# A change to a kernel

A Trainium2 kernel in raw Bass. Each change is traced through the code before it is run; then its result is given, and at the end why.

## The inputs

From the reference program:

~~~python
kernel_name = 'mk_cond_seq_d1_seqx_r8_391b67'
~~~

The reference program's inputs, by name, type and shape:

~~~text
x: float32 [128, 32, 128]
cond_1024: float32 [128, 128]
L0_cond_W_ada: float32 [128, 768]
L0_cond_b_ada: float32 [768]
L0_cond_Wq: float32 [128, 128]
L0_cond_bq: float32 [128]
L0_cond_Wk: float32 [128, 128]
L0_cond_bk: float32 [128]
L0_cond_Wv: float32 [128, 128]
L0_cond_bv: float32 [128]
L0_cond_Wo: float32 [128, 128]
L0_cond_bo: float32 [128]
L0_cond_W1: float32 [128, 512]
L0_cond_b1: float32 [512]
L0_cond_W2: float32 [512, 128]
L0_cond_b2: float32 [128]
~~~

## The kernel

This version passes the check below. Parts that the changes do not touch are left out, as marked.

~~~python
from contextlib import ExitStack
import concourse.bass as bass
from concourse import mybir
F32 = mybir.dt.float32
ALU = mybir.AluOpType
ACT = mybir.ActivationFunctionType
AX = mybir.AxisListType
class Step:
    def __init__(self, pair, parity):
        self.pair, self.parity = pair, parity
        self.t = pair * 2 + parity
    def plus(self, d):
        parity = (self.parity + d) % 2
        return Step(self.pair + (self.parity + d - parity) // 2, parity)
def dit_block(nc, x, cond, W_ada, b_ada, Wq, bq, Wk, bk, Wv, bv, Wo, bo, W1, b1, W2, b2, out):
    B, N, D = x.shape
    P = 128
    HD = 8
    H = D // HD
    Q4 = 4
    HQ = H // Q4
    FF = W1.shape[1]
    FC = FF // P
    GROUPS = B // Q4
    SB = 4
    T = SB * P
    NS = GROUPS // SB
    BS = SB * Q4
# ... lines 29 to 35 stand in the diff
        def sb(name, shape):
            return ctx.enter_context(nc.sbuf_tensor(name, shape, F32))
        def pb(name):
            return ctx.enter_context(nc.psum_tensor(name, [P, T], F32))
        def sem(name):
            return ctx.enter_context(nc.semaphore(name))
        x_sb = sb("x_sb", [P, NS * T])
        wada_sb = sb("wada_sb", [P, 6 * D])
        cond_sb = sb("cond_sb", [B, D])
        condT = sb("condT", [D, B])
# ... lines 46 to 54 stand in the diff
        bn = sb("bn", [P, GROUPS, 6])
        mean = [sb(f"mean{i}", [P, GROUPS]) for i in (1, 2)]
        rstd = [sb(f"rstd{i}", [P, GROUPS]) for i in (1, 2)]
        ln_dif, ln_m2, ln_sq, ln_var = (sb(n, [P, GROUPS]) for n in ("ln_dif", "ln_m2", "ln_sq", "ln_var"))
# ... lines 59 to 65 stand in the diff
        vexp = [sb(f"vexp{i}", [P, BS, Q4, HQ, VW]) for i in range(2)]
        smax = [sb(f"smax{i}", [P, H]) for i in range(2)]
        sdif = [sb(f"sdif{i}", [P, H * N]) for i in range(2)]
        prob = [sb(f"prob{i}", [P, H * N]) for i in range(2)]
        probT = [sb(f"probT{i}", [P, H * N]) for i in range(2)]
        rsum = [sb(f"rsum{i}", [P, H]) for i in range(2)]
        attn = [sb(f"attn{i}", [P, SB, D]) for i in range(2)]
        attnT = sb("attnT", [P, T])
        zT = sb("zT", [D, T])
        hid = sb("hid", [P, FC, T])
        ps_s = [pb("ps_s0"), pb("ps_s1")]
# ... lines 77 to 89 stand in the diff
        (q_ps, k_ps, v_ps, q_ready, k_ready, v_ready, vx_ready, vexp_ready) = map(sem, (
            "q_ps", "k_ps", "v_ps", "q_ready", "k_ready", "v_ready", "vx_ready", "vexp_ready"))
        kexp_in = [sem(f"kexp_in{i}") for i in range(2)]
        (s_ps, max_ready, dif_ready, prob_ready, probT_ps, probT_ready, o_ps, rsum_ready, attn_ready) = map(sem, (
            "s_ps", "max_ready", "dif_ready", "prob_ready", "probT_ps", "probT_ready", "o_ps", "rsum_ready",
            "attn_ready"))
        (attnT_ps, attnT_ready, wo_ps, z_ready, zT_ps, x2_ready) = map(sem, (
            "attnT_ps", "attnT_ready", "wo_ps", "z_ready", "zT_ps", "x2_ready"))
        (ff_ps, hid_ready, w2_ps, z2_ready, z2T_ps, y_ready, y_out) = map(sem, (
            "ff_ps", "hid_ready", "w2_ps", "z2_ready", "z2T_ps", "y_ready", "y_out"))
        def tokens(t):
            return x_sb[:, bass.ds(t * T, T)]
        def ada(r, t):
            return adaT[:, r, bass.ds(t * BS, BS)].unsqueeze(2).to_broadcast([D, BS, N])
        def per_batch(ap):
            return ap.rearrange("p (b q) -> p b q", q=N)
        def per_group(stat, t):
            return stat[:, bass.ds(t * SB, SB)].unsqueeze(2).to_broadcast([P, SB, D])
        SHIFT1, SCALE1, GATE1, SHIFT2, SCALE2, GATE2 = range(6)
        block = ctx.enter_context(nc.Block())
        def both_phases_loop(eng, body):
            body(Step(0, 0), True, False)
            with eng.Fori(0, (NS - 2) // 2) as i:
                body(Step(i, 1), False, False)
                body(Step(i + 1, 0), False, False)
# ... lines 115 to 142 stand in the diff
            with sp.Fori(0, NS) as t:
                sp.wait_ge(y_ready, t + 1 + FREE)
                sp.dma_start(out[bass.ds(t * BS, BS)].rearrange("(g b) q d -> (b q) g d", g=SB),
                             tokens(t).rearrange("p (g d) -> p g d", g=SB)).then_inc(y_out, 16)
# ... lines 147 to 169 stand in the diff
                nc.gpsimd.tensor_tensor(xn3, x3, per_group(mean[ln], s.t), ALU.subtract).then_inc(xn_sub, 1)
                pool.wait_ge(xn_sub, s.t + 1 + n)
                pool.wait_ge(consts_ready, 1)
                nc.gpsimd.tensor_tensor(xn3, xn3, per_group(rstd[ln], s.t), ALU.mult).then_inc(xn_ready, 1)
            def shift(s, ln):
                n = ln * NS
                pool.wait_ge(h_scaled, s.t + 1 + n)
                pool.wait_ge(consts_ready, 1)
                h = per_batch(hT[s.parity][:, :])
                nc.gpsimd.tensor_tensor(h, h, ada(SHIFT2 if ln else SHIFT1, s.t), ALU.add).then_inc(h_ready, 1)
# ... lines 180 to 192 stand in the diff
            for p in range(2):
# ... lines 194 to 231 stand in the diff
        def _(pe):
            for done in (attnT_ps, wo_ps, zT_ps, w2_ps, z2T_ps):
# ... lines 234 to 240 stand in the diff
                last.then_inc(xnT_ps, 1)
            def project(s, w, bank, done):
                nc.tensor.matmul(bank[:, :], w[:, :], hT[s.parity][:, :], start=True, stop=True).then_inc(done, 1)
            def scores(s, j):
                for b in range(Q4):
                    q = slice(j * P + b * N, j * P + (b + 1) * N)
                    last = nc.tensor.matmul(ps_s[j % 2][b * N:(b + 1) * N, :], qT[s.parity][:, q],
                                            kexp[s.parity][:, :, q], start=True, stop=True)
                last.then_inc(s_ps, 1)
            def prob_transposes(j):
                for g in range(HQ):
                    c = slice(g * P, (g + 1) * P)
                    last = nc.tensor.transpose(ps_p[j % 2][:, c], prob[j % 2][:, c], ident[:, :])
                last.then_inc(probT_ps, 1)
            def values(s, j):
                for b in range(Q4):
                    for g in range(HQ):
                        o = g * Q4 * VW
                        last = nc.tensor.matmul(ps_o[j % 2][b * N:(b + 1) * N, o:o + Q4 * VW],
                                                probT[j % 2][:, g * P + b * N:g * P + (b + 1) * N],
# ... lines 261 to 276 stand in the diff
            project(Step(0, 0), wq_sb, ps_m[0], q_ps)
# ... lines 278 to 298 stand in the diff
                        else:
                            pe.wait_ge(x2_ready, s.t - 1 + FREE)
                        xn_transposes(s.plus(1), 0)
                    if j == 1 and not final:
                        pe.wait_ge(h_scaled, s.t + 2)
                        project(s.plus(1), wq_sb, ps_m[0], q_ps)
                    if j == 2 and not final:
                        pe.wait_ge(q_ready, s.t + 2)
# ... lines 307 to 337 stand in the diff
            def out_project(s):
                pe.wait_ge(attnT_ready, s.t + 1)
                nc.tensor.matmul(ps_m[1][:, :], wo_sb[:, :], attnT[:, :], start=True, stop=True).then_inc(wo_ps, 1)
            def branch_transposes(s, v_read):
                pe.wait_ge(v_ready, v_read)
                pe.wait_ge(z_ready, s.t + 1 + FREE)
# ... lines 344 to 390 stand in the diff
        def _(act):
            act.dma_start(wada_sb[:, :], W_ada).then_inc(w_ada_in, 16)
            act.dma_start(cond_sb[:, :], cond).then_inc(w_ada_in, 16)
            for dst, src in ((wk_sb, Wk), (wq_sb, Wq), (wv_in, Wv)):
                act.dma_start(dst[:, :], src).then_inc(w_qkv_in, 16)
            act.dma_start(wo_sb[:, :], Wo).then_inc(w_late_in, 16)
# ... lines 397 to 417 stand in the diff
                if not early:
                    act.wait_ge(o_ps, s.t * SB - SB)
                rows = slice(h4 * N, (h4 + 1) * N)
                nc.scalar.activation(vexp[s.parity][rows, :, h4, :, 0:HD],
                                     vx[rows, :].rearrange("k (b g d) -> k b g d", b=BS, g=HQ),
# ... lines 423 to 428 stand in the diff
            def take_probT(n, j, early=False):
                act.wait_ge(probT_ps, n + 1)
# ... lines 431 to 449 stand in the diff
                    if j == 1 and not final:
# ... lines 451 to 478 stand in the diff
            steps = [0]
            def ln_link(instruction):
                steps[0] += 1
                instruction.then_inc(ln_step, 1)
                dve.wait_ge(ln_step, steps[0])
            def group_stats(t, j):
                nc.vector.bn_stats(bn[:, bass.ds(t * SB + j, 1), :],
                                   x_sb[:, bass.ds(t * T + j * D, D)]).then_inc(bn_done, 1)
            def combine(ln, c0, c1):
                c = slice(c0, c1)
                me, m2e, mo, m2o = (bn[:, c, i] for i in (1, 2, 4, 5))
                nc.vector.tensor_tensor(mean[ln][:, c], me, mo, ALU.add).then_inc(ln_step, 1)
                nc.vector.tensor_tensor(ln_dif[:, c], me, mo, ALU.subtract).then_inc(ln_step, 1)
                steps[0] += 2
                ln_link(nc.vector.tensor_tensor(ln_m2[:, c], m2e, m2o, ALU.add))
                nc.vector.tensor_scalar(mean[ln][:, c], mean[ln][:, c], 0.5, None, ALU.mult).then_inc(ln_step, 1)
                nc.vector.scalar_tensor_tensor(ln_sq[:, c], ln_dif[:, c], 0.25, ln_dif[:, c], ALU.mult,
                                               ALU.mult).then_inc(ln_step, 1)
                steps[0] += 2
                ln_link(nc.vector.tensor_scalar(ln_m2[:, c], ln_m2[:, c], 1.0 / D, EPS, ALU.mult, ALU.add))
                nc.vector.tensor_tensor(ln_var[:, c], ln_m2[:, c], ln_sq[:, c], ALU.add).then_inc(ln_ready, 1)
# ... lines 500 to 515 stand in the diff
                dve.wait_ge(s_ps, n + 1)
                if not early:
                    dve.wait_ge(dif_ready, n - 1)
                nc.vector.tensor_reduce(smax[j % 2][:, :], heads, axis=AX.X, op=ALU.max).then_inc(max_ready, 1)
                dve.wait_ge(max_ready, n + 1)
                if not early:
                    dve.wait_ge(prob_ready, n - 1)
                nc.vector.tensor_tensor(sdif[j % 2][:, :].rearrange("p (h k) -> p h k", h=H), heads,
                                        smax[j % 2][:, :].unsqueeze(2).to_broadcast([P, H, N]),
                                        ALU.subtract).then_inc(dif_ready, 1)
            def normalize_heads(s, j, n, early):
                heads = ps_o[j % 2][:, 0:H * VW].rearrange("p (h w) -> p h w", w=VW)
                dve.wait_ge(o_ps, n + 1)
                if not early:
                    dve.wait_ge(attn_ready, n - 1)
                nc.vector.reciprocal(rsum[j % 2][:, :].unsqueeze(2), heads[:, :, HD:VW]).then_inc(rsum_ready, 1)
                dve.wait_ge(rsum_ready, n + 1)
                if j == 0 and not early:
                    dve.wait_ge(attnT_ps, s.t - 1 + FREE)
                nc.vector.tensor_tensor(attn[s.parity][:, j, :].rearrange("p (h d) -> p h d", d=HD),
                                        heads[:, :, 0:HD], rsum[j % 2][:, :].unsqueeze(2).to_broadcast([P, H, HD]),
                                        ALU.mult).then_inc(attn_ready, 1)
            def gate(s, r, bias, bank, ps_done, zT_read, done):
                dve.wait_ge(ps_done, s.t + 1 + FREE)
                dve.wait_ge(zT_read, s.t + FREE)
                nc.vector.scalar_tensor_tensor(per_batch(zT[:, :]), per_batch(bank[:, :]), biasT[:, bias:bias + 1],
                                               ada(r, s.t), ALU.add, ALU.mult).then_inc(done, 1)
# ... lines 543 to 621 stand in the diff
_INS = ['x', 'cond_1024', 'L0_cond_W_ada', 'L0_cond_b_ada', 'L0_cond_Wq', 'L0_cond_bq', 'L0_cond_Wk', 'L0_cond_bk',
        'L0_cond_Wv', 'L0_cond_bv', 'L0_cond_Wo', 'L0_cond_bo', 'L0_cond_W1', 'L0_cond_b1', 'L0_cond_W2',
        'L0_cond_b2']
def kernel(**inputs):
# ... lines 626 to 640 left out
~~~

## The check

Each version is built for the chip and then run in the instruction-level simulator with its race detector on. The run must end, and the outputs must be finite and agree with the reference within bounds. A version can fail by a data race, a semaphore race, a deadlock, NaN or inf, wrong values, a read of memory that it has not written, or a refusal by the build. The simulator fills memory that was never written with NaN and refuses most reads of bytes that still belong to an earlier tile.

## Change 1, to the kernel above

~~~diff
--- before.py
+++ after.py
@@ -29,7 +29,7 @@
     VW = HD + 1
     EPS = 1e-05
     SCALE = float(1.0 / (HD ** 0.5))
-    KINC = 16 * H
+    KINC = 16 * HQ
     FREE = 1
     assert N == 32 and D == P and B % (Q4 * SB) == 0 and NS % 2 == 0
     with ExitStack() as ctx:
@@ -46,9 +46,12 @@
         wq_sb, wk_sb, wv_in, wv_sb, wo_sb = (sb(n, [P, D]) for n in ("wq_sb", "wk_sb", "wv_in", "wv_sb", "wo_sb"))
         w1_sb = sb("w1_sb", [P, FF])
         w2_sb = sb("w2_sb", [P, FC * D])
-        bias_rows = sb("bias_rows", [P, P])
-        biasT = sb("biasT", [P, 15])
-        ADA_B, Q_B, K_B, O_B, F2_B, F1_B, V_B = 0, 6, 7, 8, 9, 10, 14
+        bias_rows = [sb(f"bias_rows{i}", [P, P]) for i in range(2)]
+        NB0, NB1 = 9, 2 + FC
+        biasT = sb("biasT", [P, NB0 + NB1])
+        ADA_B, Q_B, K_B, V_B, O_B, F2_B, F1_B = 0, 6, 7, 8, NB0, NB0 + 1, NB0 + 2
+        kmask = sb("kmask", [P, Q4])
+        kbias = sb("kbias", [P, Q4])
         adaT = sb("adaT", [D, 6, B])
         ident = sb("ident", [P, P])
         minus_half = sb("minus_half", [P, GROUPS])
@@ -59,7 +62,7 @@
         xn = [sb(f"xn{i}", [P, T]) for i in range(2)]
         hT = [sb(f"hT{i}", [D, T]) for i in range(2)]
         qT = [sb(f"qT{i}", [P, T]) for i in range(2)]
-        kT = [sb(f"kT{i}", [P, T]) for i in range(2)]
+        kTm = sb("kTm", [P, Q4, T])
         vT = sb("vT", [P, T])
         vx = sb("vx", [P, T])
         kexp = [sb(f"kexp{i}", [P, H, T]) for i in range(2)]
@@ -77,13 +80,14 @@
         ps_p = [pb("ps_p0"), pb("ps_p1")]
         ps_o = [pb("ps_o0"), pb("ps_o1")]
         ps_m = [pb("ps_m0"), pb("ps_m1")]
-        ps_ff = [ps_s[0], ps_s[1], ps_m[1], ps_o[1]]
+        ps_ff = [ps_s[0], ps_s[1], ps_o[1], ps_p[1]]
         x_in = [sem(f"x_in{t}") for t in range(NS)]
-        (w_ada_in, w_qkv_in, w_late_in, rows_in) = map(sem, ("w_ada_in", "w_qkv_in", "w_late_in", "rows_in"))
+        (w_ada_in, w_qkv_in, w_late_in) = map(sem, ("w_ada_in", "w_qkv_in", "w_late_in"))
+        rows_in = [sem(f"rows_in{i}") for i in range(2)]
         (rows_zero, id_zero, id_ready, consts_ready, kexp_zero, vexp_zero, vexp_ones, wv_ready) = map(sem, (
             "rows_zero", "id_zero", "id_ready", "consts_ready", "kexp_zero", "vexp_zero", "vexp_ones", "wv_ready"))
-        (setupT_ready, setupT_copied, ada_ps, ada_ready) = map(sem, (
-            "setupT_ready", "setupT_copied", "ada_ps", "ada_ready"))
+        (setupT_ready, setupT_copied, ada_ps, ada_ready, kmask_ready, kbias_ready, table_loaded) = map(sem, (
+            "setupT_ready", "setupT_copied", "ada_ps", "ada_ready", "kmask_ready", "kbias_ready", "table_loaded"))
         (bn_done, ln_step, ln_ready, rstd_ready, xn_sub, xn_ready) = map(sem, (
             "bn_done", "ln_step", "ln_ready", "rstd_ready", "xn_sub", "xn_ready"))
         (xnT_ps, h_scaled, h_ready) = map(sem, ("xnT_ps", "h_scaled", "h_ready"))
@@ -115,28 +119,36 @@
             body(Step(NS // 2 - 1, 1), False, True)
         @block.sync
         def _(sp):
-            for t in range(NS):
+            def load_x(t):
                 sp.dma_start(x_sb[:, t * T:(t + 1) * T].rearrange("p (g d) -> p g d", g=SB),
                              x[t * BS:(t + 1) * BS].rearrange("(g b) q d -> (b q) g d", g=SB)).then_inc(x_in[t], 16)
-                if t == 0:
-                    sp.wait_ge(rows_zero, 1)
-                    rows = [(b_ada, ADA_B, 6), (bq, Q_B, 1), (bk, K_B, 1), (bo, O_B, 1), (b2, F2_B, 1), (b1, F1_B, FC)]
-                    for src, r, n in rows:
-                        sp.dma_start(bias_rows[r:r + n, :], src.rearrange("(r p) -> r p", p=P)).then_inc(rows_in, 16)
-                    sp.dma_start(bias_rows[V_B:V_B + 1, :].rearrange("o (h g d) -> o h g d", h=Q4, g=HQ),
-                                 bv.rearrange("(o g h d) -> o h g d", o=1, g=HQ, h=Q4)).then_inc(rows_in, 16)
-            def expand_k(s):
-                sp.wait_ge(k_ready, s.t + 1)
-                sp.wait_ge(s_ps, s.t * SB - SB)
-                for h in range(H):
-                    rows = slice(h * HD, (h + 1) * HD)
-                    sp.dma_start(kexp[s.parity][rows, h, :], kT[s.parity][rows, :]).then_inc(kexp_in[s.parity], 16)
+            def load_row(i, src, r, n):
+                sp.dma_start(bias_rows[i][r:r + n, :], src.rearrange("(r p) -> r p", p=P)).then_inc(rows_in[i], 16)
+            load_x(0)
+            sp.wait_ge(rows_zero, 2)
+            load_row(0, b_ada, ADA_B, 6)
+            load_row(0, bk, K_B, 1)
+            load_row(0, bq, Q_B, 1)
+            sp.dma_start(bias_rows[0][V_B:V_B + 1, :].rearrange("o (h g d) -> o h g d", h=Q4, g=HQ),
+                         bv.rearrange("(o g h d) -> o h g d", o=1, g=HQ, h=Q4)).then_inc(rows_in[0], 16)
+            load_x(1)
+            load_x(2)
+            load_row(1, bo, 0, 1)
+            load_row(1, b2, 1, 1)
+            load_row(1, b1, 2, FC)
+            for t in range(3, NS):
+                load_x(t)
+            def expand_k(s, early=False):
+                sp.wait_ge(k_ready, s.t * Q4 + Q4)
+                if not early:
+                    sp.wait_ge(s_ps, s.t * SB - SB)
+                for g in range(HQ):
+                    rows = slice(g * Q4 * HD, (g + 1) * Q4 * HD)
+                    sp.dma_start(kexp[s.parity][rows, g * Q4:(g + 1) * Q4, :],
+                                 kTm[rows, :, :]).then_inc(kexp_in[s.parity], 16)
             for t in range(2):
-                sp.wait_ge(kexp_zero, t + 2)
-                sp.wait_ge(k_ready, t + 1)
-                for h in range(H):
-                    rows = slice(h * HD, (h + 1) * HD)
-                    sp.dma_start(kexp[t][rows, h, :], kT[t][rows, :]).then_inc(kexp_in[t], 16)
+                sp.wait_ge(kexp_zero, 2 * t + 2)
+                expand_k(Step(0, t), True)
             with sp.Fori(1, NS // 2) as i:
                 expand_k(Step(i, 0))
                 expand_k(Step(i, 1))
@@ -147,23 +159,21 @@
             sp.wait_ge(y_out, 16 * NS)
         @block.gpsimd
         def _(pool):
-            pool.memset(bias_rows[:, :], 0.0).then_inc(rows_zero, 1)
+            for i in range(2):
+                pool.memset(bias_rows[i][:, :], 0.0).then_inc(rows_zero, 1)
             pool.memset(ident[:, :], 0.0).then_inc(id_zero, 1)
             pool.memset(minus_half[:, :], -0.5).then_inc(consts_ready, 1)
             pool.wait_ge(id_zero, 1)
             pool.affine_select(out=ident[:, :], in_=ident[:, :], compare_op=ALU.not_equal, fill=1.0, base=0,
                                pattern=[[-1, P]], channel_multiplier=1).then_inc(id_ready, 1)
-            pool.wait_ge(w_qkv_in, 48)
-            pool.tensor_copy(wv_sb[:, :].rearrange("p (h g d) -> p h g d", h=Q4, g=HQ),
-                             wv_in[:, :].rearrange("p (g h d) -> p h g d", h=Q4, g=HQ)).then_inc(wv_ready, 1)
-            pool.memset(kexp[0][:, H // 2:H, :], 0.0).then_inc(kexp_zero, 1)
             def rstd_of(ln, c0, c1, count):
                 pool.wait_ge(ln_ready, count)
                 pool.tensor_tensor(rstd[ln][:, c0:c1], ln_var[:, c0:c1], minus_half[:, c0:c1],
                                    ALU.pow).then_inc(rstd_ready, 1)
-            def normalize(s, ln):
+            def normalize(s, ln, unused=False):
                 n = ln * NS
-                pool.wait_ge(xnT_ps, s.t - 1 + n)
+                if not unused:
+                    pool.wait_ge(xnT_ps, s.t - 1 + n)
                 pool.wait_ge(consts_ready, 1)
                 x3 = tokens(s.t).rearrange("p (g d) -> p g d", g=SB)
                 xn3 = xn[s.parity][:, :].rearrange("p (g d) -> p g d", g=SB)
@@ -180,13 +190,15 @@
             pool.wait_ge(consts_ready, 1)
             rstd_of(0, 0, SB, 1)
             pool.wait_ge(rstd_ready, 1)
-            x3 = tokens(0).rearrange("p (g d) -> p g d", g=SB)
-            xn3 = xn[0][:, :].rearrange("p (g d) -> p g d", g=SB)
-            nc.gpsimd.tensor_tensor(xn3, x3, per_group(mean[0], 0), ALU.subtract).then_inc(xn_sub, 1)
-            pool.wait_ge(xn_sub, 1)
-            nc.gpsimd.tensor_tensor(xn3, xn3, per_group(rstd[0], 0), ALU.mult).then_inc(xn_ready, 1)
+            normalize(Step(0, 0), 0, True)
+            pool.wait_ge(w_qkv_in, 48)
+            pool.tensor_copy(wv_sb[:, :].rearrange("p (h g d) -> p h g d", h=Q4, g=HQ),
+                             wv_in[:, :].rearrange("p (g h d) -> p h g d", h=Q4, g=HQ)).then_inc(wv_ready, 1)
             shift(Step(0, 0), 0)
-            rstd_of(0, SB, GROUPS, 2)
+            pool.memset(kexp[0][:, H // 2:H, :], 0.0).then_inc(kexp_zero, 1)
+            rstd_of(0, SB, 2 * SB, 2)
+            pool.wait_ge(rstd_ready, 2)
+            normalize(Step(0, 1), 0, True)
             for p in range(2):
                 pool.memset(vexp[p][:, :, :, :, :], 0.0).then_inc(vexp_zero, 1)
             pool.wait_ge(vexp_zero, 2)
@@ -194,38 +206,33 @@
                 for h4 in range(Q4):
                     pool.memset(vexp[p][32 * h4:32 * h4 + 32, :, h4, :, HD:VW], 1.0).then_inc(vexp_ones, 1)
             pool.wait_ge(vexp_ones, 2 * Q4)
-            pool.wait_ge(rstd_ready, 2)
-            x3 = tokens(1).rearrange("p (g d) -> p g d", g=SB)
-            xn3 = xn[1][:, :].rearrange("p (g d) -> p g d", g=SB)
-            nc.gpsimd.tensor_tensor(xn3, x3, per_group(mean[0], 1), ALU.subtract).then_inc(xn_sub, 1)
-            pool.wait_ge(xn_sub, 2)
-            nc.gpsimd.tensor_tensor(xn3, xn3, per_group(rstd[0], 1), ALU.mult).then_inc(xn_ready, 1)
-            pool.memset(kexp[1][:, :, :], 0.0).then_inc(kexp_zero, 1)
+            shift(Step(0, 1), 0)
+            rstd_of(0, 2 * SB, 3 * SB, 3)
+            pool.wait_ge(rstd_ready, 3)
             normalize(Step(1, 0), 0)
-            with pool.Fori(0, (NS - 4) // 2 + 0) as i:
-                for d in (1, 2):
-                    s = Step(i, 0).plus(d)
-                    shift(s, 0)
-                    normalize(s.plus(2), 0)
-            shift(Step(NS // 2 - 2, 1), 0)
-            normalize(Step(NS // 2 - 1, 1), 0)
+            rstd_of(0, 3 * SB, GROUPS, 4)
+            pool.wait_ge(rstd_ready, 4)
+            normalize(Step(1, 1), 0)
+            with pool.Fori(1, NS // 2 - 1) as i:
+                for parity in range(2):
+                    shift(Step(i, parity), 0)
+                    normalize(Step(i + 1, parity), 0)
             shift(Step(NS // 2 - 1, 0), 0)
             shift(Step(NS // 2 - 1, 1), 0)
-            rstd_of(1, 0, (NS - 2) * SB, 3)
-            pool.wait_ge(rstd_ready, 3)
+            rstd_of(1, 0, (NS - 2) * SB, 5)
+            pool.wait_ge(rstd_ready, 5)
             normalize(Step(0, 0), 1)
             normalize(Step(0, 1), 1)
             shift(Step(0, 0), 1)
-            rstd_of(1, (NS - 2) * SB, GROUPS, 4)
-            pool.wait_ge(rstd_ready, 4)
             normalize(Step(1, 0), 1)
-            with pool.Fori(0, (NS - 4) // 2) as i:
-                for d in (1, 2):
-                    s = Step(i, 0).plus(d)
-                    shift(s, 1)
-                    normalize(s.plus(2), 1)
-            shift(Step(NS // 2 - 2, 1), 1)
-            normalize(Step(NS // 2 - 1, 1), 1)
+            shift(Step(0, 1), 1)
+            rstd_of(1, (NS - 2) * SB, GROUPS, 6)
+            pool.wait_ge(rstd_ready, 6)
+            normalize(Step(1, 1), 1)
+            with pool.Fori(1, NS // 2 - 1) as i:
+                for parity in range(2):
+                    shift(Step(i, parity), 1)
+                    normalize(Step(i + 1, parity), 1)
             shift(Step(NS // 2 - 1, 0), 1)
             shift(Step(NS // 2 - 1, 1), 1)
         @block.tensor
@@ -234,7 +241,7 @@
                 pe.sem_inc(done, FREE)
             def xn_transposes(s, ln):
                 pe.wait_ge(xn_ready, s.t + 1 + ln * NS)
-                bank = ps_p[s.parity] if ln else ps_m[0]
+                bank = ps_p[0] if ln else ps_m[0]
                 for j in range(SB):
                     last = nc.tensor.transpose(bank[:, j * P:(j + 1) * P], xn[s.parity][:, j * P:(j + 1) * P],
                                                ident[:, :])
@@ -261,16 +268,22 @@
                                                 vexp[s.parity][:, j * Q4 + b, :, g, :], start=True, stop=True)
                 last.then_inc(o_ps, 1)
             pe.wait_ge(id_ready, 1)
-            pe.wait_ge(rows_in, 16 * 7)
-            nc.tensor.transpose(ps_m[0][:, 0:P], bias_rows[:, :], ident[:, :]).then_inc(setupT_ready, 1)
             pe.wait_ge(w_ada_in, 32)
             nc.tensor.transpose(ps_m[1][:, 0:P], cond_sb[:, :], ident[:, :]).then_inc(setupT_ready, 1)
-            pe.wait_ge(setupT_copied, 2)
-            for r in range(6):
-                bank, c = ps_o[r // 4], r % 4 * B
-                nc.tensor.matmul(bank[:, c:c + B], wada_sb[:, r * D:(r + 1) * D], condT[:, :],
+            pe.wait_ge(rows_in[0], 16 * 4)
+            nc.tensor.transpose(ps_p[0][:, 0:P], bias_rows[0][:, :], ident[:, :]).then_inc(setupT_ready, 1)
+            pe.wait_ge(setupT_copied, 1)
+            def condition(r, bank):
+                nc.tensor.matmul(bank[:, :B], wada_sb[:, r * D:(r + 1) * D], condT[:, :],
                                  start=True, stop=True).then_inc(ada_ps, 1)
+            condition(SCALE1, ps_o[0])
+            condition(SHIFT1, ps_o[1])
             xn_transposes(Step(0, 0), 0)
+            condition(GATE1, ps_s[0])
+            condition(SHIFT2, ps_s[1])
+            pe.wait_ge(ada_ready, 2)
+            condition(SCALE2, ps_o[0])
+            condition(GATE2, ps_o[1])
             pe.wait_ge(h_ready, 1)
             pe.wait_ge(w_qkv_in, 48)
             project(Step(0, 0), wk_sb, ps_m[1], k_ps)
@@ -278,21 +291,21 @@
             pe.wait_ge(wv_ready, 1)
             pe.wait_ge(q_ready, 1)
             project(Step(0, 0), wv_sb, ps_m[0], v_ps)
-            pe.wait_ge(kexp_in[0], KINC)
-            scores(Step(0, 0), 0)
+            pe.wait_ge(rows_in[1], 16 * 3)
+            nc.tensor.transpose(ps_p[1][:, 0:P], bias_rows[1][:, :], ident[:, :]).then_inc(setupT_ready, 1)
+            pe.wait_ge(ada_ready, 6)
+            pe.wait_ge(setupT_copied, 3)
+            pe.wait_ge(vexp_ones, 2 * Q4)
+            pe.wait_ge(w_late_in, 48)
             def attend(s, first, final):
                 for j in range(SB):
                     n = s.t * SB + j
-                    if j < SB - 1:
-                        if not (first and j == 0):
-                            pe.wait_ge(dif_ready, n)
-                        scores(s, j + 1)
-                    elif not final:
-                        nx = s.plus(1)
-                        pe.wait_ge(dif_ready, n)
-                        pe.wait_ge(q_ready, nx.t + 1)
-                        pe.wait_ge(kexp_in[nx.parity], (nx.pair + 1) * KINC)
-                        scores(nx, 0)
+                    if j == 0:
+                        pe.wait_ge(q_ready, s.t + 1)
+                        pe.wait_ge(kexp_in[s.parity], (s.pair + 1) * KINC)
+                    if not (first and j < 2):
+                        pe.wait_ge(dif_ready, n - 1)
+                    scores(s, j)
                     if j == 0 and not final:
                         if first:
                             pe.wait_ge(v_ready, 1)
@@ -307,31 +320,32 @@
                         project(s.plus(1), wv_sb, ps_m[0], v_ps)
                     if j == 3 and not first:
                         out_project(s.plus(-1))
-                    pe.wait_ge(prob_ready, n + 1)
+                    if not (first and j == 0):
+                        pe.wait_ge(prob_ready, n)
+                        if not (first and j < 3):
+                            pe.wait_ge(probT_ready, n - 2)
+                        prob_transposes((j - 1) % SB)
                     if not (first and j < 2):
+                        before = s if j > 1 else s.plus(-1)
                         pe.wait_ge(probT_ready, n - 1)
-                    prob_transposes(j)
-                    if not (first and j == 0):
-                        before = s if j else s.plus(-1)
-                        pe.wait_ge(probT_ready, n)
                         pe.wait_ge(vexp_ready, before.t * Q4 + Q4)
-                        if not (first and j < 3):
-                            pe.wait_ge(attn_ready, n - 2)
-                        values(before, (j - 1) % SB)
+                        if not (first and j < 4):
+                            pe.wait_ge(attn_ready, n - 3)
+                        values(before, (j - 2) % SB)
                     if j == 0 and not final:
                         pe.wait_ge(h_ready, s.t + 2)
                         if first:
-                            pe.wait_ge(k_ready, 1)
+                            pe.wait_ge(k_ready, Q4)
                         else:
                             pe.wait_ge(z_ready, s.t - 1 + FREE)
                         project(s.plus(1), wk_sb, ps_m[1], k_ps)
-                    if j == 1 and not first:
+                    if j == 2 and not first:
                         attn_transposes(s.plus(-1), NS if final else s.t + 2)
                     if j == 3 and not first:
                         branch_transposes(s.plus(-1), NS if final else s.t + 2)
             def attn_transposes(s, k_read):
                 pe.wait_ge(attn_ready, s.t * SB + SB)
-                pe.wait_ge(k_ready, k_read)
+                pe.wait_ge(k_ready, k_read * Q4)
                 for j in range(SB):
                     last = nc.tensor.transpose(ps_m[1][:, j * P:(j + 1) * P], attn[s.parity][:, j, :], ident[:, :])
                 last.then_inc(attnT_ps, 1)
@@ -344,47 +358,59 @@
                 for j in range(SB):
                     last = nc.tensor.transpose(ps_m[0][:, j * P:(j + 1) * P], zT[:, j * P:(j + 1) * P], ident[:, :])
                 last.then_inc(zT_ps, 1)
-            pe.wait_ge(vexp_ones, 2 * Q4)
-            pe.wait_ge(w_late_in, 48)
             both_phases_loop(pe, attend)
+            def up(s, c, first):
+                if c == 0:
+                    pe.wait_ge(h_ready, s.t + 1 + NS)
+                if not first:
+                    pe.wait_ge(hid_ready, s.t * FC - FC + c + 1)
+                nc.tensor.matmul(ps_ff[c][:, :], w1_sb[:, c * P:(c + 1) * P], hT[s.parity][:, :],
+                                 start=True, stop=True).then_inc(ff_ps, 1)
             last_s = Step(NS // 2 - 1, 1)
+            s0 = Step(0, 0)
+            pe.wait_ge(prob_ready, GROUPS)
+            pe.wait_ge(probT_ready, GROUPS - 2)
+            prob_transposes(SB - 1)
+            pe.wait_ge(probT_ready, GROUPS - 1)
+            pe.wait_ge(attn_ready, GROUPS - 3)
+            values(last_s, SB - 2)
+            xn_transposes(s0, 1)
             pe.wait_ge(probT_ready, GROUPS)
             pe.wait_ge(attn_ready, GROUPS - 2)
             values(last_s, SB - 1)
+            pe.wait_ge(dif_ready, GROUPS)
+            up(s0, 0, True)
+            up(s0, 1, True)
             attn_transposes(last_s, NS)
+            up(s0, 2, True)
             out_project(last_s)
-            xn_transposes(Step(0, 0), 1)
+            up(s0, 3, True)
+            pe.wait_ge(h_scaled, NS + 1)
+            xn_transposes(s0.plus(1), 1)
             pe.wait_ge(x2_ready, NS - 1 + FREE)
             branch_transposes(last_s, NS)
-            def up(s, first):
-                pe.wait_ge(h_ready, s.t + 1 + NS)
-                for c in range(FC):
-                    if not first:
-                        pe.wait_ge(hid_ready, s.t * FC - FC + c + 1)
-                    nc.tensor.matmul(ps_ff[c][:, :], w1_sb[:, c * P:(c + 1) * P], hT[s.parity][:, :],
-                                     start=True, stop=True).then_inc(ff_ps, 1)
             def branch2_transposes(s):
-                pe.wait_ge(z2_ready, s.t + 1)
+                pe.wait_ge(z2_ready, s.t + 1 + FREE)
                 pe.wait_ge(x2_ready, NS + FREE)
                 pe.wait_ge(y_ready, s.t + FREE)
                 for j in range(SB):
                     last = nc.tensor.transpose(ps_m[0][:, j * P:(j + 1) * P], zT[:, j * P:(j + 1) * P], ident[:, :])
                 last.then_inc(z2T_ps, 1)
             def feed(s, first, final):
-                up(s, first)
                 if not first:
+                    for c in range(FC):
+                        up(s, c, False)
                     branch2_transposes(s.plus(-1))
-                if not final:
-                    if not first:
-                        pe.wait_ge(h_scaled, s.t + NS)
-                    xn_transposes(s.plus(1), 1)
+                    if not final:
+                        pe.wait_ge(h_scaled, s.t + 1 + NS)
+                        xn_transposes(s.plus(1), 1)
                 for c in range(FC):
                     pe.wait_ge(hid_ready, s.t * FC + c + 1)
+                    if c == 0 and not first:
+                        pe.wait_ge(z2_ready, s.t + FREE)
                     last = nc.tensor.matmul(ps_o[0][:, :], w2_sb[:, c * D:(c + 1) * D], hid[:, c, :],
                                             start=(c == 0), stop=(c == FC - 1))
                 last.then_inc(w2_ps, 1)
-            pe.wait_ge(z_ready, NS + FREE)
-            pe.wait_ge(attn_ready, GROUPS)
             both_phases_loop(pe, feed)
             branch2_transposes(last_s)
         @block.scalar
@@ -397,21 +423,27 @@
             act.dma_start(w1_sb[:, :], W1).then_inc(w_late_in, 16)
             act.dma_start(w2_sb[:, :].rearrange("p (c d) -> p c d", c=FC),
                           W2.rearrange("(c p) d -> p c d", p=P)).then_inc(w_late_in, 16)
+            act.wait_ge(consts_ready, 1)
+            nc.scalar.activation(prob[0][:, 0:1], minus_half[:, 0:1], ACT.Exp).then_inc(table_loaded, 1)
             def with_bias(dst, bank, r, done):
                 nc.scalar.activation(dst, bank[:, :], ACT.Identity, bias=biasT[:, r:r + 1]).then_inc(done, 1)
             def take_k(s, early=False):
                 act.wait_ge(k_ps, s.t + 1)
                 if not early:
-                    act.wait_ge(kexp_in[s.parity], s.pair * KINC)
-                with_bias(kT[s.parity][:, :], ps_m[1], K_B, k_ready)
+                    before = s.plus(-1)
+                    act.wait_ge(kexp_in[before.parity], (before.pair + 1) * KINC)
+                for h4 in range(Q4):
+                    nc.scalar.activation(kTm[:, h4, :], ps_m[1][:, :], ACT.Identity, scale=kmask[:, h4:h4 + 1],
+                                         bias=kbias[:, h4:h4 + 1]).then_inc(k_ready, 1)
             def take_q(s, early=False):
                 act.wait_ge(q_ps, s.t + 1)
                 if not early:
                     act.wait_ge(s_ps, s.t * SB - SB)
                 with_bias(qT[s.parity][:, :], ps_m[0], Q_B, q_ready)
-            def take_v(s):
+            def take_v(s, early=False):
                 act.wait_ge(v_ps, s.t + 1)
-                act.wait_ge(vx_ready, s.t)
+                if not early:
+                    act.wait_ge(vx_ready, s.t)
                 with_bias(vT[:, :], ps_m[0], V_B, v_ready)
             def place_v(s, h4, early=False):
                 act.wait_ge(vx_ready, s.t + 1)
@@ -423,6 +455,8 @@
                                      ACT.Copy).then_inc(vexp_ready, 1)
             def exps(n, j, early=False):
                 act.wait_ge(dif_ready, n + 1)
+                if early:
+                    act.wait_ge(table_loaded, 1)
                 if not early:
                     act.wait_ge(probT_ps, n - 1)
                 nc.scalar.activation(prob[j % 2][:, :], sdif[j % 2][:, :], ACT.Exp, scale=SCALE).then_inc(prob_ready, 1)
@@ -431,19 +465,24 @@
                 if not early:
                     act.wait_ge(o_ps, n - 1)
                 nc.scalar.activation(probT[j % 2][:, :], ps_p[j % 2][:, :], ACT.Copy).then_inc(probT_ready, 1)
+            def gelu(s, c, first):
+                act.wait_ge(ff_ps, s.t * FC + c + 1)
+                if not first:
+                    act.wait_ge(w2_ps, s.t + FREE)
+                nc.scalar.activation(hid[:, c, :], ps_ff[c][:, :], ACT.Gelu,
+                                     bias=biasT[:, F1_B + c:F1_B + c + 1]).then_inc(hid_ready, 1)
             def take_attnT(t):
                 act.wait_ge(attnT_ps, t + 1 + FREE)
                 act.wait_ge(wo_ps, t + FREE)
                 nc.scalar.activation(attnT[:, :], ps_m[1][:, :], ACT.Copy).then_inc(attnT_ready, 1)
-            act.wait_ge(setupT_copied, 1)
+            act.wait_ge(kbias_ready, 1)
             s0 = Step(0, 0)
             take_k(s0, True)
             take_q(s0, True)
+            take_v(s0, True)
             act.wait_ge(vexp_zero, 2)
-            take_v(s0)
             for h4 in range(Q4):
                 place_v(s0, h4, True)
-            exps(0, 0, True)
             def attend(s, first, final):
                 for j in range(SB):
                     n = s.t * SB + j
@@ -451,28 +490,29 @@
                         take_q(s.plus(1), first)
                     if j == 2 and not final:
                         take_v(s.plus(1))
-                    take_probT(n, j, first and j < 2)
+                    if not (first and j == 0):
+                        take_probT(n - 1, (j - 1) % SB, first and j < 3)
                     if j == 3 and not final:
                         place_v(s.plus(1), 0, first)
                         place_v(s.plus(1), 1, first)
-                    if not (final and j == SB - 1):
-                        exps(n + 1, j + 1, first and j == 0)
+                    exps(n, j, first and j < 2)
                     if j == 0 and not final:
-                        take_k(s.plus(1), first)
-                    if j == 1 and not first:
+                        take_k(s.plus(1))
+                    if j == 2 and not first:
                         take_attnT(s.t - 1)
                     if j == 3 and not final:
                         place_v(s.plus(1), 2, first)
                         place_v(s.plus(1), 3, first)
             both_phases_loop(act, attend)
-            take_attnT(NS - 1)
+            take_probT(GROUPS - 1, SB - 1)
+            for c in range(FC):
+                if c == 2:
+                    take_attnT(NS - 1)
+                gelu(s0, c, True)
             def gelus(s, first, final):
-                for c in range(FC):
-                    act.wait_ge(ff_ps, s.t * FC + c + 1)
-                    if not first:
-                        act.wait_ge(w2_ps, s.t + FREE)
-                    nc.scalar.activation(hid[:, c, :], ps_ff[c][:, :], ACT.Gelu,
-                                         bias=biasT[:, F1_B + c:F1_B + c + 1]).then_inc(hid_ready, 1)
+                if not first:
+                    for c in range(FC):
+                        gelu(s, c, False)
             both_phases_loop(act, gelus)
         @block.vector
         def _(dve):
@@ -500,16 +540,17 @@
             def scale_h(s, ln, early=False):
                 n = ln * NS
                 dve.wait_ge(xnT_ps, s.t + 1 + n)
-                if ln:
+                if ln and not early:
                     dve.wait_ge(ff_ps, s.t * FC - FC)
                 elif not early:
                     dve.wait_ge(v_ps, s.t - 1)
-                bank = ps_p[s.parity] if ln else ps_m[0]
+                bank = ps_p[0] if ln else ps_m[0]
                 nc.vector.tensor_tensor(per_batch(hT[s.parity][:, :]), per_batch(bank[:, :]),
                                         ada(SCALE2 if ln else SCALE1, s.t), ALU.mult).then_inc(h_scaled, 1)
-            def v_blocks(s):
+            def v_blocks(s, early=False):
                 dve.wait_ge(v_ready, s.t + 1)
-                dve.wait_ge(vexp_ready, s.t * Q4)
+                if not early:
+                    dve.wait_ge(vexp_ready, s.t * Q4)
                 nc.vector.transpose(vx[:, :], vT[:, :]).then_inc(vx_ready, 1)
             def less_max(n, j, early=False):
                 heads = ps_s[j % 2][:, :].rearrange("p (h k) -> p h k", h=H)
@@ -543,79 +584,100 @@
             def add_branch(s, ps_done, done):
                 dve.wait_ge(ps_done, s.t + 1 + FREE)
                 nc.vector.tensor_tensor(tokens(s.t), ps_m[0][:, :], tokens(s.t), ALU.add).then_inc(done, 1)
-            for done in (x2_ready, z_ready, y_ready):
+            for done in (x2_ready, z_ready, z2_ready, y_ready):
                 dve.sem_inc(done, FREE)
-            dve.memset(kexp[0][:, 0:H // 2, :], 0.0).then_inc(kexp_zero, 1)
+            def stats_of(t):
+                for j in range(SB):
+                    group_stats(t, j)
             dve.wait_ge(x_in[0], 16)
-            for j in range(SB):
-                group_stats(0, j)
+            stats_of(0)
             dve.wait_ge(bn_done, SB)
             combine(0, 0, SB)
+            dve.wait_ge(id_ready, 1)
+            nc.vector.tensor_reduce(kmask[:, :], ident[:, :].rearrange("p (g h d) -> p h g d", g=HQ, h=Q4),
+                                    axis=AX.XY, op=ALU.add).then_inc(kmask_ready, 1)
             dve.wait_ge(setupT_ready, 1)
-            nc.vector.tensor_copy(biasT[:, :], ps_m[0][:, 0:15]).then_inc(setupT_copied, 1)
+            nc.vector.tensor_copy(condT[:, :], ps_m[1][:, 0:P]).then_inc(setupT_copied, 1)
             dve.wait_ge(setupT_ready, 2)
-            nc.vector.tensor_copy(condT[:, :], ps_m[1][:, 0:P]).then_inc(setupT_copied, 1)
+            nc.vector.tensor_copy(biasT[:, 0:NB0], ps_p[0][:, 0:NB0]).then_inc(setupT_copied, 1)
             dve.wait_ge(setupT_copied, 2)
-            for r in range(6):
-                bank, c = ps_o[r // 4], r % 4 * B
-                dve.wait_ge(ada_ps, 4 if r < 4 else 6)
-                nc.vector.tensor_scalar(adaT[:, r, :], bank[:, c:c + B], biasT[:, ADA_B + r:ADA_B + r + 1],
+            dve.wait_ge(kmask_ready, 1)
+            nc.vector.tensor_scalar(kbias[:, :], kmask[:, :], biasT[:, K_B:K_B + 1], None, ALU.mult).then_inc(
+                kbias_ready, 1)
+            def take_condition(count, r, bank):
+                dve.wait_ge(ada_ps, count)
+                nc.vector.tensor_scalar(adaT[:, r, :], bank[:, :B], biasT[:, ADA_B + r:ADA_B + r + 1],
                                         1.0 if r in (SCALE1, SCALE2) else 0.0, ALU.add, ALU.add).then_inc(ada_ready, 1)
-            dve.wait_ge(ada_ready, 6)
+            take_condition(1, SCALE1, ps_o[0])
+            take_condition(2, SHIFT1, ps_o[1])
+            dve.wait_ge(ada_ready, 2)
             scale_h(Step(0, 0), 0, True)
-            for t in range(1, NS):
-                dve.wait_ge(x_in[t], 16)
-            with dve.Fori(1, NS) as t:
-                for j in range(SB):
-                    group_stats(t, j)
-            dve.wait_ge(bn_done, GROUPS)
-            combine(0, SB, GROUPS)
-            v_blocks(Step(0, 0))
-            less_max(0, 0, True)
+            dve.memset(kexp[0][:, 0:H // 2, :], 0.0).then_inc(kexp_zero, 1)
+            dve.wait_ge(x_in[1], 16)
+            stats_of(1)
+            dve.wait_ge(bn_done, 2 * SB)
+            dve.wait_ge(rstd_ready, 1)
+            combine(0, SB, 2 * SB)
+            take_condition(3, GATE1, ps_s[0])
+            take_condition(4, SHIFT2, ps_s[1])
+            take_condition(5, SCALE2, ps_o[0])
+            take_condition(6, GATE2, ps_o[1])
+            dve.wait_ge(setupT_ready, 3)
+            nc.vector.tensor_copy(biasT[:, NB0:NB0 + NB1], ps_p[1][:, 0:NB1]).then_inc(setupT_copied, 1)
+            v_blocks(Step(0, 0), True)
+            for p in range(2):
+                dve.memset(kexp[1][:, p * H // 2:(p + 1) * H // 2, :], 0.0).then_inc(kexp_zero, 1)
             def attend(s, first, final):
                 for j in range(SB):
                     n = s.t * SB + j
-                    if not (final and j == SB - 1):
-                        less_max(n + 1, j + 1, first and j == 0)
+                    less_max(n, j, first and j < 2)
                     if j == 0 and not final:
                         scale_h(s.plus(1), 0, first)
                     if j == 3 and not first:
                         gate(s.plus(-1), GATE1, O_B, ps_m[1], wo_ps, zT_ps, z_ready)
-                    if not (first and j == 0):
-                        before = s if j else s.plus(-1)
-                        normalize_heads(before, (j - 1) % SB, n - 1, first and j < 3)
+                    if not (first and j < 2):
+                        normalize_heads(s if j > 1 else s.plus(-1), (j - 2) % SB, n - 2, first)
                     if j == 2 and not final:
                         v_blocks(s.plus(1))
                     if j == 3 and not first:
                         add_branch(s.plus(-1), zT_ps, x2_ready)
                         dve.wait_ge(x2_ready, s.t + FREE)
-                        for g in range(SB):
-                            group_stats(s.plus(-1).t, g)
+                        stats_of(s.plus(-1).t)
+                    if first:
+                        for t in ((2,), (3, 4), (5, 6), (7,))[j]:
+                            dve.wait_ge(x_in[t], 16)
+                            stats_of(t)
+                        if j == 0:
+                            dve.wait_ge(bn_done, 3 * SB)
+                            dve.wait_ge(rstd_ready, 2)
+                            combine(0, 2 * SB, 3 * SB)
+                        if j == 3:
+                            dve.wait_ge(bn_done, GROUPS)
+                            dve.wait_ge(rstd_ready, 3)
+                            combine(0, 3 * SB, GROUPS)
                     if final and j == 0:
                         dve.wait_ge(bn_done, GROUPS + (NS - 2) * SB)
-                        dve.wait_ge(rstd_ready, 2)
+                        dve.wait_ge(rstd_ready, 4)
                         combine(1, 0, (NS - 2) * SB)
             both_phases_loop(dve, attend)
             last_s = Step(NS // 2 - 1, 1)
+            normalize_heads(last_s, SB - 2, GROUPS - 2, False)
+            scale_h(Step(0, 0), 1, True)
             normalize_heads(last_s, SB - 1, GROUPS - 1, False)
             gate(last_s, GATE1, O_B, ps_m[1], wo_ps, zT_ps, z_ready)
-            scale_h2_first = Step(0, 0)
-            dve.wait_ge(xnT_ps, 1 + NS)
-            nc.vector.tensor_tensor(per_batch(hT[0][:, :]), per_batch(ps_p[0][:, :]), ada(SCALE2, 0),
-                                    ALU.mult).then_inc(h_scaled, 1)
+            scale_h(Step(0, 1), 1, True)
             add_branch(last_s, zT_ps, x2_ready)
             dve.wait_ge(x2_ready, NS + FREE)
-            for g in range(SB):
-                group_stats(last_s.t, g)
+            stats_of(last_s.t)
             dve.wait_ge(bn_done, 2 * GROUPS)
-            dve.wait_ge(rstd_ready, 3)
+            dve.wait_ge(rstd_ready, 5)
             combine(1, (NS - 2) * SB, GROUPS)
             def feed(s, first, final):
                 if not first:
                     gate(s.plus(-1), GATE2, F2_B, ps_o[0], w2_ps, z2T_ps, z2_ready)
                     add_branch(s.plus(-1), z2T_ps, y_ready)
-                if not final:
-                    scale_h(s.plus(1), 1)
+                    if not final:
+                        scale_h(s.plus(1), 1)
             both_phases_loop(dve, feed)
             gate(last_s, GATE2, F2_B, ps_o[0], w2_ps, z2T_ps, z2_ready)
             add_branch(last_s, z2T_ps, y_ready)
~~~

### Trace

1. Hunks, in order:
   - `KINC` becomes 16*HQ.
   - `bias_rows` splits into two tiles and `biasT` is renumbered; `kmask` and `kbias` are new.
   - `kT[2]` becomes one `kTm`; `ps_ff` moves to ps_s0, ps_s1, ps_o1, ps_p1.
   - `rows_in` is split; `kmask_ready`, `kbias_ready` and `table_loaded` are new.
   - Sync: load order, and `expand_k` with HQ DMAs and `kexp_zero` at `2 * t + 2`.
   - Pool: two row memsets, the `kexp[0]` memset moved after `shift(Step(0, 0), 0)`, `kexp[1]` memsets dropped, rstd in more pieces.
   - PE: condition matmuls spread over four banks; values lag by two; tail reordered.
   - ACT: table preload, four masked k copies, probT one later, `gelu`.
   - DVE: setup reordered, `kexp[1]` memsets added, `normalize_heads` lagging two.

2. Sizes: B=128, H=16, HQ=4, GROUPS=32, T=512, NS=8. `kTm` grows SBUF by 4 KiB per partition; the two `kexp` tiles are 64 KiB, `vexp` 18 KiB, x 16 KiB. The total stays well under the 208 KiB usable.

3. Does the mask place heads correctly? The reduce of `ident` viewed as `p h g d` over XY gives 1 where h4 = (p//8)%4. `scale=kmask`, `bias=kbias` gives k+b on those rows and 0 elsewhere. The DMA for g copies rows 32g to 32g+31 into heads 4g to 4g+3, so head h holds only rows 8h to 8h+7. Four DMAs of 16 equal KINC=64. ScalarE takes [128,1] pointer scale and bias, as the Trainium skill's ScalarE page says. Values are right.

4. Is `kTm` overwritten while DMAs read it? `take_k(s)` waits `kexp_in[before.parity]` at `(before.pair + 1) * KINC`. For s=1 that is kexp_in[0]≥64; for s=2, kexp_in[1]≥64; for s=7, kexp_in[0]≥256. Each is the full count, so every reader has finished. k_ready climbs by 4 and `s.t * Q4 + Q4` matches.

5. Setup banks. condT leaves ps_m1 under setupT_copied≥1 before k is projected. SCALE2 and GATE2 reuse ps_o0 and ps_o1 after ada_ready≥2. `pe.wait_ge(ada_ready, 6)` and `setupT_copied` 3 precede scores and prob transposes. rows_in totals are 64 and 48, matching 16*4 and 16*3. ACT reads `biasT` after `kbias_ready`, which DVE reaches only after setupT_copied≥2. Closed.

6. `kexp_zero`, by increment:
   - Pool raises it once: `pool.memset(kexp[0][:, H // 2:H, :], 0.0)`, after `shift(Step(0, 0), 0)`.
   - DVE raises it once for `kexp[0][:, 0:H // 2, :]` and then twice for the halves of `kexp[1]`.
   - Sync waits 2 for t=0 and 4 for t=1.

   The wait for 4 needs all four. The wait for 2 is meant to be the two halves of `kexp[0]`, but DVE's first two increments (`kexp[0]` low, `kexp[1]` low) also make 2.

7. Does anything hold DVE's `kexp[1]` memset until Pool's memset is done? DVE's waits before it are: x_in[0] and x_in[1], bn_done, id_ready, setupT_ready 1 to 3, kmask_ready, ada_ps up to 6, ada_ready 2, xnT_ps 1, rstd_ready 1, v_ready 1.
   - rstd_ready 1 is Pool's first rstd, before the memset.
   - v_ready 1 comes from `take_v(s0, True)`, after v_ps, which needs wv_ready 1, q_ready 1 and h_ready 1. In Pool's order wv_ready and h_ready both precede the memset. ACT's `vexp_zero` wait stands after `take_v`.
   - setupT_ready 3 comes from PE after `rows_in[1]`; PE's `vexp_ones` wait stands after that transpose.

   None depends on anything Pool does at or after the memset. So the two increments are unordered.

8. Did the old order close this? Formerly Pool's `kexp[1]` memset followed normalization work that depends on DVE's stats, which DVE issued after its `kexp[0]` memset; there the first two increments were fixed. The move to two DVE memsets for `kexp[1]` and a late Pool memset removes that. Consequence: sync may pass 2 with only k_ready≥4 further required, and DMAs for g=2,3 may write `kexp[0]` heads 8 to 15 while Pool still zeroes them.

9. Attention pipeline, n=s.t*4+j. Scores n wait dif_ready≥n-1 (ps_s of n-2 free). Transposes of n-1 wait prob_ready≥n and probT_ready≥n-2. Values of n-2 wait probT_ready≥n-1 and attn_ready≥n-3. At n=5: 4, 5, 3, 4, 2, each the right reuse bound. First trips skip only banks covered in step 5.

10. Tail. up(0,0/1) follows dif_ready 32; up(0,2) on ps_o1 follows attn_ready 32 inside `attn_transposes`; up(0,3) on ps_p1 follows probT_ready 32. `xn_transposes(s0, 1)` on ps_p0 follows probT_ready≥31. In `feed`, the first w2 matmul of step t waits z2_ready≥t+1, so ps_o0 has been read; gelu waits w2_ps≥t+1. No circular wait appears: gelu 0 and 1 precede `take_attnT`, and PE issues up 0 and 1 before `attn_transposes`.

11. rstd counts: Pool raises 1 to 6; DVE's combines wait 1, 2, 3, 4, 5 in turn. bn_done at the final j=0 is 32+24, supplied by steps 1 to 6. No stall.

12. Weighing: data flow, banks and counts close. The remaining fault is the `kexp_zero` wait at 2, which Pool+DVE or DVE+DVE can satisfy. The unordered increments hold on every schedule; the memory overlap that follows needs particular timing. The forecast is a semaphore race on `kexp_zero`, with a data race on `kexp[0]` as its possible companion.

Verdict before the run: it fails with a semaphore race (chance of passing: 17 in 100).

### Result

The version failed with a semaphore race.

~~~text
SemaphoreRace: DVE (I-1700) increments semaphore 117:kexp_zero from 2 to 3 and is not ordered after SP (I-69)'s wait for it >= 2, which can be met by Pool (I-163) (incremented it to 2) and also by this update: on hardware the wait may pass after either.
~~~

## Trying a fix

Steps 6 and 7 found this fault: DVE (I-1700) is the first `kexp[1]` memset, raising 117:kexp_zero from 2 to 3; Pool (I-163) is the `kexp[0]` upper-half memset, and SP (I-69) waits for 2. DVE must wait for both `kexp[0]` halves first.

~~~diff
--- before.py
+++ after.py
@@ -626,4 +626,5 @@
             nc.vector.tensor_copy(biasT[:, NB0:NB0 + NB1], ps_p[1][:, 0:NB1]).then_inc(setupT_copied, 1)
             v_blocks(Step(0, 0), True)
+            dve.wait_ge(kexp_zero, 2)
             for p in range(2):
                 dve.memset(kexp[1][:, p * H // 2:(p + 1) * H // 2, :], 0.0).then_inc(kexp_zero, 1)
~~~

Before the new wait only the two `kexp[0]` memsets can raise the semaphore, so both later increments follow the two that SP counted. The new risk is a deadlock, but Pool reaches its memset after `shift(Step(0, 0), 0)`, whose `h_scaled` DVE has already supplied. The wait for 4 keeps its count. A second fault hidden in the reordered setup or tail remains the larger risk. Chance of passing: 77 in 100.

The patched version passed the check.

The run confirms that the new wait closes the race; the patched version was not run on a chip. The patch cures the fault but adds more order than needed: DVE's `kexp[1]` memsets now wait for Pool's memset of another tile, and that overlap is given up. "DVE must wait" is too strong, since one semaphore per `kexp` tile, with a wait for 2 on each, would need no such order. No other printed place needs the same mend.

## Why change 1 failed

The rule behind the message is that an increment that a wait for at least a count did not count is safe if it is ordered after the wait or after the increments that the wait counted, and races only if it is ordered after neither. Before the change the second clause held: Pool zeroed `kexp[1]` after its own `kexp[0]` memset and after `ln_ready` 2, which DVE raised after its half.

A chip could be harmed (not run): zeros could be left over keys in heads 8 to 15.

The trace in hindsight. The forecast of a semaphore race was right, and for the right cause. Steps 6 and 7 decided it. Step 7 is incomplete where it says "DVE's waits before it are": `setupT_copied` 2 and the `ln_step` waits are missing, though both are DVE's own increments and change nothing. The other recounts agree: 64 and 48 for `rows_in`, 256 for s=7, 32+24 for `bn_done`. The companion data race on `kexp[0]` was named only as possible, and no run shows it; in the patched version SP's wait for 2 needs Pool's memset. The failing run does not itself test steps 9 to 11; the patched version keeps those lines unchanged and passes, which agrees with them but tests none of them alone.

To carry over. When instructions that raise one counting semaphore move between engines or within a queue, check each wait for at least a count: an increment that it does not count is safe if it is ordered after the wait or after the increments that it counts.
